# A change to a kernel

A Trainium2 kernel in raw Bass. Each change is traced through the code before it is run; then its result is given, and at the end why.

## The inputs

From the reference program:

~~~python
kernel_name = 'mk_vit_tower_cls_d1_tok_img1024_r4_6b4f64'
~~~

The reference program's inputs, by name, type and shape:

~~~text
x: float32 [16, 3, 96, 96]
cls_tok: float32 [1, 1, 256]
L0_tok_W: float32 [256, 768]
L0_tok_b: float32 [256]
L0_tok_cls_token: float32 [1, 1, 256]
L0_tok_pos_embedding: float32 [1, 37, 256]
L0_attn_wq: float32 [256, 256]
L0_attn_wk: float32 [256, 256]
L0_attn_wv: float32 [256, 256]
L0_attn_wo: float32 [256, 256]
L0_ffn_W1: float32 [1024, 256]
L0_ffn_b1: float32 [1024]
L0_ffn_W2: float32 [256, 1024]
L0_ffn_b2: float32 [256]
L0_ffn_scale: float32 []
~~~

## The kernel

This version passes the check below. Parts that the changes do not touch are left out, as marked.

~~~python
from contextlib import ExitStack
import numpy as np
import concourse.bass as bass
from concourse import mybir
F32 = mybir.dt.float32
F32R = mybir.dt.float32r
ALU = mybir.AluOpType
ACT = mybir.ActivationFunctionType
P = 128
B, CH, IMG, PATCH = 16, 3, 96, 16
NPATCH = (IMG // PATCH) ** 2
S = NPATCH + 2
D = 256
KD = CH * PATCH * PATCH
HID = 1024
EPS = 1e-5
KC, DC, HC = KD // P, D // P, HID // P
HALVES = 2
HB = B // HALVES
HT = HB * S
GROUP_IMAGES = (3, 3, 2)
GH = len(GROUP_IMAGES)
NG = HALVES * GH
GT = max(GROUP_IMAGES) * S
BLOCKS = (P, P, HT - 2 * P)
RANK = 4
PIECES = 3
PK = KC // PIECES
NROWS = 3 + 1 + NPATCH
LO_ROWS = 64
BANK = 512
WARM = 10
OFF_BLOCK = 1e30
C_ID = 0
C_ATT = C_ID + P
C_PM = C_ATT + 3
C_GM = C_PM + HB
C_IM = C_GM + HB
C_SE = C_IM + RANK
C_SP = C_SE + 1
C_IND = C_SP + 1
NCONST = C_IND + GT
# ... lines 43 to 61 left out
def images_of(g):
    return sum(GROUP_IMAGES[:g % GH]), GROUP_IMAGES[g % GH]
def span(g):
    b0, nb = images_of(g)
    return slice(b0 * S, (b0 + nb) * S), nb * S
def build(nc, x_t, w_t, rows, consts, wq, wk, wv_t, wo_t, w1_t, w2_t, b1_t, b2_t, scale, out_t):
    ctx = ExitStack()
    with ctx:
        def sb(name, shape, dt=F32):
            return ctx.enter_context(nc.sbuf_tensor(name, shape, dt))
        def sem(name):
            return ctx.enter_context(nc.semaphore(name))
        scratch = nc.dram_tensor("scratch", [B, D, S], F32, kind="Internal").ap()
# ... lines 75 to 97 left out
        warm = sb("warm", [1, 2])
        warm_in = sb("warm_in", [P, P])
        expo = sb("expo", [GT, 1])
        h = sb("h", [GT, NG, D])
        xn = sb("xn", [GT, NG, D])
# ... lines 103 to 118 left out
        h2 = sb("h2", [GT, NG, D])
        h2T = xT
        x2T = w[:, :, :].rearrange("p k d -> p (k d)")[:, 0:HALVES * DC * HT].rearrange(
            "p (h c t) -> p h c t", h=HALVES, c=DC)
        x2_hi = sb("x2_hi", [P, HALVES, DC, HT], F32R)
        x2_lo = sb("x2_lo", [P, HALVES, DC, HT], F32R)
# ... lines 125 to 127 left out
        ev_raw = sb("ev_raw", [P, D])
        ev_hi = sb("ev_hi", [P, D], F32R)
        ev = sb("ev", [P, HALVES, D], F32R)
        e4 = sb("e4", [P, HALVES, D])
        gm = sb("gm", [P, HALVES, HT])
        even1 = sb("even1", [P, DC, P])
        odd1 = sb("odd1", [P, DC, P])
        even2 = sb("even2", [P, HALVES, DC, P])
        odd2 = sb("odd2", [P, HALVES, DC, RANK * HB])
        outT = tT
        xr_flat = xr[:, :, :, :].rearrange("p h k t -> p (h k t)")
        xh_flat = x_hi[:, :, :, :].rearrange("p h k t -> p (h k t)")
        o2 = [flat[:, HC * HT:HC * HT + len(BLOCKS) * D].rearrange("p (o d) -> p o d", d=D)
# ... lines 141 to 144 left out
        bank = [ctx.enter_context(nc.psum_tensor(f"bank{i}", [P, BANK], F32)) for i in range(8)]
        def tok_bank(g):
            return bank[g % GH]
        def xT_bank(half, c):
            return bank[((3, 4), (1, 2))[half][c]]
        def t_bank(half, c):
            return bank[((5, 6), (3, 4))[half][c]]
        def v_bank(g):
            return bank[(7, 0, 6, 5, 0, 7)[g]]
        def score_bank(g):
            return bank[(3, 4, 5, 1, 2, 6)[g]]
        pT_bank = score_bank
        def oT_bank(g):
            return bank[(7, 0, 6, 5, 3, 4)[g]]
        def o2T_bank(half, c):
            return bank[((3, 4), (2, 6))[half][c]]
        def y_bank(g):
            return bank[(0, 7, 5, 2, 6, 0)[g]]
        def hid_bank(k):
            return bank[(1, 3, 4, 5)[k % 4]]
        def x2T_bank(half, c):
            return bank[((2, 6), (0, 7))[half][c]]
        end_bank = (bank[2], bank[6])
        even_bank, odd_bank = bank[0], bank[7]
# ... lines 169 to 173 left out
        ld_w1, ld_w2, ld_vec = sem("ld_hid_w"), sem("ld_out_w"), sem("ld_vec")
# ... lines 175 to 180 left out
        pe_tok, pe_amat, pe_xT, pe_T, pe_v, pe_s, pe_pT, pe_oT, pe_o2T, pe_y = (
            sem(n) for n in ("pe_tok", "pe_amat", "pe_xT", "pe_T", "pe_v", "pe_s", "pe_pT", "pe_oT", "pe_o2T", "pe_y"))
        pe_x2T, pe_h2T, pe_p, pe_ev, pe_e4, pe_f1, pe_g, pe_out, pe_f2 = (
            sem(n) for n in ("pe_x2T", "pe_h2T", "pe_p", "pe_ev", "pe_e4", "pe_f1", "pe_g", "pe_out", "pe_f2"))
        h_ready, var_ready, rstd_ready, xn_ready, amat_ready, xT_first, xT_second, tT_ready, v_ready = (
            sem(n) for n in ("h_ready", "var_ready", "rstd_ready", "xn_ready", "amat_ready", "xT_first", "xT_second",
                             "tT_ready", "v_ready"))
        sc_ready, exp_ready, pr_ready, pT_ready, oT_ready, o2T_ready, h2_ready = (
            sem(n) for n in ("sc_ready", "exp_ready", "pr_ready", "pT_ready", "oT_ready", "o2T_ready", "h2_ready"))
        x2T_first, x2T_second, x2hi_first, x2hi_second, x2lo_ready, h2T_ready, phi_ready, pm_ready, ev_ready, odd1_ready, even1_ready, even2_ready, odd2_ready, e4_ready, gelu_ready, gs_ready, gm_ready, out_ready = (
            sem(n) for n in ("x2T_first", "x2T_second", "x2hi_first", "x2hi_second", "x2lo_ready", "h2T_ready", "phi_ready", "pm_ready", "ev_ready",
                             "odd1_ready", "even1_ready", "even2_ready", "odd2_ready", "e4_ready",
                             "gelu_ready", "gs_ready", "gm_ready", "out_ready"))
        init_done, dve_chain, warm_ready = sem("init_done"), sem("dve_chain"), sem("warm_ready")
        def factors(half, first, c):
            return x2T[:, half, c, :].rearrange("p (b s) -> p s b", s=S)[:, first:first + 2 * RANK - 1:2, :]
        def inner(t):
            return t.unsqueeze(2).to_broadcast([P, RANK, 4, HB])
        def outer(t):
            return t.unsqueeze(1).to_broadcast([P, RANK, RANK, HB])
        def four(t):
            return t.rearrange("p (i r b) -> p i r b", i=RANK, b=HB)
        block = ctx.enter_context(nc.Block())
        @block.sync
        def _(sync):
# ... lines 206 to 217 left out
            for i in range(PIECES):
                k = slice(PK * i, PK * (i + 1))
                sync.dma_start(xr[:, 1, k, :], x_t[1, :, k, :]).then_inc(ld_x[PIECES + i], 16)
            sync.dma_start(wv_sb[:, :, :], wv_t).then_inc(ld_wv, 16)
            sync.dma_start(w1[:, :, :], w1_t).then_inc(ld_w1, 16)
            sync.dma_start(wo_sb[:, :, :], wo_t).then_inc(ld_wo, 16)
            sync.dma_start(w2[:, :, :], w2_t).then_inc(ld_w2, 16)
            sync.dma_start(b1_sb[:, :], b1_t).then_inc(ld_vec, 16)
            sync.dma_start(b2_sb[:, :], b2_t).then_inc(ld_vec, 16)
            sync.dma_start(scale_sb[:, :], scale.to_broadcast([P, 1])).then_inc(ld_vec, 16)
            for half in range(HALVES):
                for n, (b0, b1) in enumerate(((0, sum(GROUP_IMAGES[:2])), (sum(GROUP_IMAGES[:2]), HB))):
# ... lines 230 to 249 left out
            def powers(n):
                for i in range(GH):
                    t = span(i)[1]
                    pool.wait_ge(var_ready, GH * n + i + 1)
                    nc.gpsimd.tensor_tensor(rstd[0:t, n, i:i + 1], ve[0:t, n, i:i + 1], expo[0:t, 0:1],
                                            ALU.pow).then_inc(rstd_ready, 1)
# ... lines 256 to 269 left out
        def _(act):
            act.wait_ge(init_done, 1)
            nc.scalar.activation(warm[0:1, 0:1], expo[0:1, 0:1], ACT.Exp)
            def x_high(i):
                act.wait_ge(ld_x[i], 16)
                half, k = i // PIECES, slice(PK * (i % PIECES), PK * (i % PIECES + 1))
                nc.scalar.copy(x_hi[:, half, k, :], xr[:, half, k, :]).then_inc(xhi_done, 1)
            def w_high(i):
                for landed in (ld_w0 if i == 0 else ld_w[i:i + 1]):
                    act.wait_ge(landed, 16)
                k = slice(PK * i, PK * (i + 1))
                nc.scalar.copy(w_hi[:, k, :], w[:, k, :]).then_inc(whi_done, 1)
            def h_rows(g):
                n = span(g)[1]
                act.wait_ge(pe_tok, g + 1)
                nc.scalar.copy(h[0:n, g, :], tok_bank(g)[0:n, 0:D]).then_inc(h_ready, 1)
            def move_xT(half):
                act.wait_ge(pe_xT, DC * half + 1)
                nc.scalar.copy(xT[:, half, 0, :], xT_bank(half, 0)[:, 0:HT]).then_inc(xT_first, 1)
            def move_v(g):
                n = span(g)[1]
                act.wait_ge(pe_v, g + 1)
                nc.scalar.copy(v[0:n, g, :], v_bank(g)[0:n, 0:D]).then_inc(v_ready, 1)
            def exps(g):
                n = span(g)[1]
                act.wait_ge(sc_ready, g + 1)
                nc.scalar.activation(pr[0:n, g, 0:n], sc[0:n, g, 0:n], ACT.Exp, bias=negmax[0:n, g:g + 1],
                                     scale=-1.0, accum_out=rsum[0:n, g:g + 1]).then_inc(exp_ready, 1)
            def move_oT(g):
                b0, nb = images_of(g)
                act.wait_ge(pe_oT, g + 1)
                nc.scalar.copy(oT[:, g // GH, b0:b0 + nb, :, :], oT_bank(g)[:, 0:DC * nb * S]
                               .rearrange("p (c b q) -> p b c q", c=DC, b=nb))\
                    .then_inc(oT_ready, 1)
            def move_o2T(half, c):
                act.wait_ge(pe_o2T, DC * half + c + 1)
                nc.scalar.copy(o2T[:, half, c, :], o2T_bank(half, c)[:, 0:HT]).then_inc(o2T_ready, 1)
            def move_x2T(half):
                act.wait_ge(pe_x2T, DC * half + 1)
                nc.scalar.copy(x2_hi[:, half, 0, :], x2T_bank(half, 0)[:, 0:HT]).then_inc(x2hi_first, 1)
                nc.scalar.copy(x2T[:, half, 0, :], x2T_bank(half, 0)[:, 0:HT]).then_inc(x2T_first, 1)
            def first_factors(half):
                act.wait_ge(x2T_first, half + 1)
                act.wait_ge(x2T_second, half + 1)
                if half:
                    act.wait_ge(pe_p, half)
                    act.wait_ge(pe_ev, half)
                for c in range(DC):
                    nc.scalar.copy(four(even1[:, c, :]), inner(factors(half, 1, c))).then_inc(even1_ready, 1)
                for c in range(DC):
                    nc.scalar.copy(four(odd1[:, c, :]), inner(factors(half, 2, c))).then_inc(odd1_ready, 1)
            def move_h2T(half):
                for c in range(DC):
                    act.wait_ge(pe_h2T, DC * half + c + 1)
                    nc.scalar.copy(h2T[:, half, c, :], end_bank[c][:, 0:HT]).then_inc(h2T_ready, 1)
            def p_high(half):
                act.wait_ge(pe_p, half + 1)
                if half:
                    act.wait_ge(pm_ready, half)
                nc.scalar.copy(p_hi[:, :], odd_bank[:, 0:HT]).then_inc(phi_ready, 1)
            def gelus(half, ks):
                for k in ks:
                    act.wait_ge(pe_f1, HC * half + k + 1)
                    if half:
                        act.wait_ge(pe_g, 1)
                    nc.scalar.activation(gr[:, k, :], hid_bank(k)[:, 0:HT], ACT.Gelu,
                                         bias=b1_sb[:, k:k + 1]).then_inc(gelu_ready, 1)
            def w1_high(c):
                act.wait_ge(ld_w1, 16)
                nc.scalar.copy(w1_hi[:, c, :], w1[:, c, :]).then_inc(w1hi_done, 1)
            def w2_high(c):
                act.wait_ge(ld_w2, 16)
                k = slice(4 * c, 4 * c + 4)
                nc.scalar.copy(w2_hi[:, k, :], w2[:, k, :]).then_inc(w2hi_done, 1)
            for i in range(1, PIECES):
                w_high(i)
                x_high(i)
            w_high(0)
            for g in range(GH):
                x_high(PIECES + g)
                h_rows(g)
            act.wait_ge(pe_amat, 1)
            nc.scalar.mul(amat[:, :, :].rearrange("p c d -> p (c d)"), bank[5][:, :], -0.25).then_inc(amat_ready, 1)
            move_xT(0)
            h_rows(3)
            w1_high(0)
            w1_high(1)
            w2_high(0)
            move_v(0)
            for g in range(GH):
                exps(g)
            w2_high(1)
            h_rows(4)
            h_rows(5)
            move_v(1)
            move_oT(0)
            move_v(2)
            move_oT(1)
            move_xT(1)
            move_oT(2)
            move_v(3)
            for g in range(GH, NG):
                exps(g)
            move_v(4)
            move_v(5)
            move_o2T(0, 0)
            nc.scalar.activation(warm[0:1, 1:2], expo[0:1, 0:1], ACT.Gelu)
            for g in range(GH, NG):
                move_oT(g)
            move_x2T(0)
            first_factors(0)
            p_high(0)
            move_o2T(1, 0)
            act.wait_ge(ld_vec, 48)
            gelus(0, range(6))
            move_h2T(0)
            gelus(0, range(6, 7))
            move_h2T(1)
            gelus(0, range(7, HC))
            move_x2T(1)
            first_factors(1)
# ... lines 391 to 393 left out
        def _(dve):
            chained = [0]
            def then(instruction):
                chained[0] += 1
                instruction.then_inc(dve_chain, 1)
                dve.wait_ge(dve_chain, chained[0])
            def w_low(i):
                k = slice(PK * i, PK * (i + 1))
                for landed in (ld_w0 if i == 0 else ld_w[i:i + 1]):
                    dve.wait_ge(landed, 16)
                dve.wait_ge(whi_done, i if i else PIECES)
                nc.vector.tensor_tensor(w_lo[:, k, :], w[:, k, :], w_hi[:, k, :], ALU.subtract).then_inc(wlo_done, 1)
            def x_low(i):
                half, k = i // PIECES, slice(PK * (i % PIECES), PK * (i % PIECES + 1))
                dve.wait_ge(ld_x[i], 16)
                dve.wait_ge(xhi_done, i)
                nc.vector.tensor_tensor(x_lo[:, half, k, :], xr[:, half, k, :], x_hi[:, half, k, :],
                                        ALU.subtract).then_inc(xlo_done, 1)
            def norm_begin(n, rows_, ready, g):
                t, i = span(g)[1], g % GH
                dve.wait_ge(ready, g + 1)
                nc.vector.bn_stats(stats[0:t, n, i, :], rows_[0:t, g, :]).then_inc(dve_chain, 1)
                chained[0] += 1
                return chained[0]
            def norm_end(n, g, stats_written):
                t, i = span(g)[1], g % GH
                dve.wait_ge(dve_chain, stats_written)
                then(nc.vector.bn_aggr(mv[0:t, n, i, :], stats[0:t, n, i, :]))
                nc.vector.tensor_scalar(ve[0:t, n, i:i + 1], mv[0:t, n, i, 1:2], EPS, None, ALU.add)\
                    .then_inc(var_ready, 1)
            def norm_stats(n, rows_, ready, g):
                norm_end(n, g, norm_begin(n, rows_, ready, g))
            def norm_rows(n, rows_, g):
                t, i = span(g)[1], g % GH
                dve.wait_ge(rstd_ready, GH * n + i + 1)
                if n >= HALVES:
                    dve.wait_ge(pe_xT, DC * (n - 1))
                nc.vector.tensor_scalar(xn[0:t, g, :], rows_[0:t, g, :], mv[0:t, n, i, 0:1], rstd[0:t, n, i:i + 1],
                                        ALU.subtract, ALU.mult).then_inc(xn_ready, 1)
            def move_xT(half):
                dve.wait_ge(pe_xT, DC * half + DC)
                nc.vector.tensor_copy(xT[:, half, 1, :], xT_bank(half, 1)[:, 0:HT]).then_inc(xT_second, 1)
            def move_o2T(half, c):
                dve.wait_ge(pe_o2T, DC * half + c + 1)
                nc.vector.tensor_copy(o2T[:, half, c, :], o2T_bank(half, c)[:, 0:HT]).then_inc(o2T_ready, 1)
            def move_T(half):
                for c in range(DC):
                    dve.wait_ge(pe_T, DC * half + c + 1)
                    nc.vector.tensor_copy(tT[:, half, c, :], t_bank(half, c)[:, 0:HT]).then_inc(tT_ready, 1)
            def masked_max(g):
                nb = images_of(g)[1]
                n = nb * S
                dve.wait_ge(pe_s, g + 1)
                nc.vector.tensor_tensor_reduce(
                    out=sc[0:n, g, 0:n].rearrange("p (b k) -> p b k", k=S),
                    in0=score_bank(g)[0:n, 0:n].rearrange("p (b k) -> p b k", k=S),
                    in1=con[0:n, C_ATT:C_ATT + nb].unsqueeze(2).to_broadcast([n, nb, S]),
                    scale=1.0, scalar=3e38, op0=ALU.add, op1=ALU.min,
                    accum_out=negmax[0:n, g:g + 1]).then_inc(sc_ready, 1)
            def softmax_end(g):
                n = span(g)[1]
                dve.wait_ge(exp_ready, g + 1)
                then(nc.vector.reciprocal(rinv[0:n, g:g + 1], rsum[0:n, g:g + 1]))
                nc.vector.tensor_scalar(pr[0:n, g, 0:n], pr[0:n, g, 0:n], rinv[0:n, g:g + 1], None,
                                        ALU.mult).then_inc(pr_ready, 1)
            def move_pT(g):
                n = span(g)[1]
                dve.wait_ge(pe_pT, g + 1)
                nc.vector.tensor_copy(pT[0:n, g, 0:n], pT_bank(g)[0:n, 0:n]).then_inc(pT_ready, 1)
            def residual(g):
                n = span(g)[1]
                dve.wait_ge(pe_y, g + 1)
                nc.vector.tensor_tensor(h2[0:n, g, :], y_bank(g)[0:n, 0:D], h[0:n, g, :], ALU.add)\
                    .then_inc(h2_ready, 1)
            def second_norm(half):
                begun = None
                for g in range(GH * half, GH * (half + 1)):
                    residual(g)
                    if begun is not None:
                        norm_end(2 + half, g - 1, begun)
                    begun = norm_begin(2 + half, h2, h2_ready, g)
                    if g > GH * half:
                        norm_rows(2 + half, h2, g - 1)
                norm_end(2 + half, g, begun)
                norm_rows(2 + half, h2, g)
            def second_T(half):
                dve.wait_ge(pe_x2T, DC * half + DC)
                nc.vector.tensor_copy(x2_hi[:, half, 1, :], x2T_bank(half, 1)[:, 0:HT]).then_inc(x2hi_second, 1)
                nc.vector.tensor_copy(x2T[:, half, 1, :], x2T_bank(half, 1)[:, 0:HT]).then_inc(x2T_second, 1)
            def x2_low(half):
                for c in range(DC):
                    dve.wait_ge((x2T_first, x2T_second)[c], half + 1)
                    nc.vector.tensor_tensor(x2_lo[:, half, c, :], x2T[:, half, c, :], x2_hi[:, half, c, :],
                                            ALU.subtract).then_inc(x2lo_ready, 1)
            def factors_ready(half):
                dve.wait_ge(pe_ev, half + 1)
                then(nc.vector.tensor_scalar(ev_raw[:, :], even_bank[:, 0:D], scale_sb[:, 0:1], None, ALU.mult))
                then(nc.vector.tensor_copy(ev_hi[:, :], ev_raw[:, :]))
                nc.vector.scalar_tensor_tensor(out=ev[:, half, :], in0=ev_raw[:, :],
                                               scalar=con[:, C_SE:C_SE + 1], in1=ev_hi[:, :],
                                               op0=ALU.mult, op1=ALU.subtract).then_inc(ev_ready, 1)
            def second_even(half):
                dve.wait_ge(pe_e4, half + 1)
                for j in range(RANK):
                    rows_ = slice(32 * j, 32 * (j + 1))
                    last = nc.vector.tensor_tensor(
                        e4[rows_, half, :].rearrange("p (i o) -> p i o", i=RANK),
                        even_bank[rows_, j:D:RANK].unsqueeze(1).to_broadcast([32, RANK, D // RANK]),
                        con[rows_, C_IM:C_IM + RANK].unsqueeze(2).to_broadcast([32, RANK, D // RANK]), ALU.mult)
                last.then_inc(e4_ready, 1)
            def projection_parts(half):
                dve.wait_ge(phi_ready, half + 1)
                then(nc.vector.scalar_tensor_tensor(out=p_part[:, :], in0=odd_bank[:, 0:HT],
                                                    scalar=con[:, C_SP:C_SP + 1], in1=p_hi[:, :],
                                                    op0=ALU.mult, op1=ALU.subtract))
                nc.vector.tensor_tensor(
                    pm[:, half, :].rearrange("p (b s) -> p b s", s=S),
                    p_part[:, :].rearrange("p (b s) -> p b s", s=S),
                    con[:, C_PM:C_PM + HB].unsqueeze(2).to_broadcast([P, HB, S]), ALU.mult).then_inc(pm_ready, 1)
            def split_g(half, ks):
                for k in ks:
                    dve.wait_ge(gelu_ready, HC * half + k + 1)
                    if half:
                        dve.wait_ge(pe_out, 1)
                    then(nc.vector.tensor_copy(g_hi[:, k, :], gr[:, k, :]))
                    nc.vector.tensor_tensor(g_lo[:, k, :], gr[:, k, :], g_hi[:, k, :], ALU.subtract)\
                        .then_inc(gs_ready, 1)
# ... lines 521 to 527 left out
            def finish(half):
                for c in range(DC):
                    dve.wait_ge(pe_f2, DC * half + c + 1)
                    dve.wait_ge(h2T_ready, DC * half + c + 1)
                    nc.vector.scalar_tensor_tensor(out=outT[:, half, c, :], in0=end_bank[c][:, 0:HT],
                                                   scalar=b2_sb[:, c:c + 1], in1=h2T[:, half, c, :],
                                                   op0=ALU.add, op1=ALU.add).then_inc(out_ready, 1)
            def w1_low(c):
                dve.wait_ge(w1hi_done, c + 1)
                nc.vector.tensor_tensor(w1_lo[:, c, :], w1[:, c, :], w1_hi[:, c, :], ALU.subtract).then_inc(w1lo_done, 1)
            def w2_low(c):
                k = slice(4 * c, 4 * c + 4)
                dve.wait_ge(w2hi_done, c + 1)
                nc.vector.tensor_tensor(w2_lo[:, k, :], w2[:, k, :], w2_hi[:, k, :], ALU.subtract).then_inc(w2lo_done, 1)
# ... lines 542 to 548 left out
            then(nc.vector.tensor_copy(add_hl[LO_ROWS:LO_ROWS + NROWS, :], add_rows[LO_ROWS:LO_ROWS + NROWS, :]))
            nc.vector.tensor_copy(add_hl[0:NROWS, :], add_rows[0:NROWS, :])
            nc.vector.tensor_tensor(add_hl[LO_ROWS:LO_ROWS + NROWS, :], add_rows[LO_ROWS:LO_ROWS + NROWS, :],
                                    add_hl[LO_ROWS:LO_ROWS + NROWS, :], ALU.subtract).then_inc(rows_done, 1)
            w_low(0)
            x_low(PIECES)
            norm_stats(0, h, h_ready, 0)
            x_low(PIECES + 1)
            norm_stats(0, h, h_ready, 1)
            norm_rows(0, h, 0)
            norm_stats(0, h, h_ready, 2)
            norm_rows(0, h, 1)
            norm_rows(0, h, 2)
            x_low(PIECES + 2)
            move_xT(0)
            norm_stats(1, h, h_ready, 3)
            move_T(0)
            norm_rows(1, h, 3)
            for g in range(GH):
                masked_max(g)
            w1_low(0)
            w1_low(1)
            for g in range(GH):
                softmax_end(g)
            norm_stats(1, h, h_ready, 4)
            norm_rows(1, h, 4)
            for g in range(GH):
                move_pT(g)
            norm_stats(1, h, h_ready, 5)
            norm_rows(1, h, 5)
            w2_low(0)
            move_xT(1)
            move_T(1)
            w2_low(1)
            for g in range(GH, NG):
# ... lines 584 to 591 left out
            x2_low(0)
            dve.wait_ge(ld_vec, 48)
            factors_ready(0)
            projection_parts(0)
            move_o2T(1, 1)
            second_norm(1)
            split_g(0, range(6))
            second_T(1)
            split_g(0, range(6, 7))
            x2_low(1)
            split_g(0, range(7, HC))
            factors_ready(1)
            projection_parts(1)
            second_even(0)
            mask_g(0)
            split_g(1, range(1))
            finish(0)
# ... lines 609 to 613 left out
        def _(pe):
            ident = con[:, C_ID:C_ID + P]
            def three(out, s_hi, s_lo, m_hi, m_lo, start, stop):
                nc.tensor.matmul(out, s_lo, m_hi, start=start, stop=False)
                nc.tensor.matmul(out, s_hi, m_lo, start=False, stop=False)
                return nc.tensor.matmul(out, s_hi, m_hi, start=False, stop=stop)
            def tok_piece(g, i):
                half, (cols, n) = g // GH, span(g)
                for k in range(PK * i, PK * (i + 1)):
                    three(tok_bank(g)[0:n, 0:D], x_hi[:, half, k, cols], x_lo[:, half, k, cols],
                          w_hi[:, k, :], w_lo[:, k, :], k == 0, False)
            def tok_rows(g):
                n = span(g)[1]
                pe.wait_ge(rows_done, 1)
                nc.tensor.matmul(tok_bank(g)[0:n, 0:D], ind[:, 0:n], add_hl[:, :], start=False, stop=True)\
                    .then_inc(pe_tok, 1)
            def tok_group(g, pieces=range(PIECES)):
                pe.wait_ge(h_ready, g - GH + 1)
                pe.wait_ge(wlo_done, PIECES)
                for i in pieces:
                    pe.wait_ge(xlo_done, PIECES + i)
                    tok_piece(g, i)
                if PIECES - 1 in pieces:
                    tok_rows(g)
            def to_T(rows_, half, c, out, done, ready=None, before=0):
                for g in range(half * GH, (half + 1) * GH):
                    cols, n = span(g)
                    if ready is not None:
                        pe.wait_ge(ready, before + g + 1)
                    last = nc.tensor.transpose(out[:, cols], rows_[0:n, g, P * c:P * (c + 1)], ident[0:n, 0:n])
                last.then_inc(done, 1)
            def x_T(half):
                if half:
                    pe.wait_ge(h_ready, NG)
                for c in range(DC):
                    to_T(xn, half, c, xT_bank(half, c), pe_xT, xn_ready)
            def t_T(half):
                pe.wait_ge(amat_ready, 1)
                if half:
                    pe.wait_ge(pT_ready, 2)
                for k in range(DC):
                    pe.wait_ge((xT_first, xT_second)[k], half + 1)
                    for c in range(DC):
                        last = nc.tensor.matmul(t_bank(half, c)[:, 0:HT], amat[:, k, P * c:P * (c + 1)],
                                                xT[:, half, k, :], start=k == 0, stop=k == DC - 1)
                        if k == DC - 1:
                            last.then_inc(pe_T, 1)
            def values(g):
                half, (cols, n) = g // GH, span(g)
                pe.wait_ge(ld_wv, 16)
                if g:
                    pe.wait_ge(*((h_ready, 4), (tT_ready, DC), (pT_ready, GH), (oT_ready, 2), (oT_ready, 1))[g - 1])
                for k in range(DC):
                    last = nc.tensor.matmul(v_bank(g)[0:n, 0:D], xT[:, half, k, cols], wv_sb[:, k, :],
                                            start=k == 0, stop=k == DC - 1)
                last.then_inc(pe_v, 1)
            def scores(g):
                half, (cols, n) = g // GH, span(g)
                pe.wait_ge(tT_ready, DC * (half + 1))
                if half:
                    pe.wait_ge(oT_ready, GH)
                for k in range(DC):
                    last = nc.tensor.matmul(score_bank(g)[0:n, 0:n], tT[:, half, k, cols], xT[:, half, k, cols],
                                            start=k == 0, stop=k == DC - 1)
                last.then_inc(pe_s, 1)
            def attend_T(g):
                n = span(g)[1]
                pe.wait_ge(pr_ready, g + 1)
                nc.tensor.transpose(pT_bank(g)[0:n, 0:n], pr[0:n, g, 0:n], ident[0:n, 0:n]).then_inc(pe_pT, 1)
            def attend(g):
                n = span(g)[1]
                pe.wait_ge(pT_ready, g + 1)
                pe.wait_ge(v_ready, g + 1)
                pe.wait_ge(*((v_ready, 1), (v_ready, 2), (v_ready, 3), (v_ready, 4), (o2T_ready, DC), (o2T_ready, DC))[g])
                for c in range(DC):
                    last = nc.tensor.matmul(oT_bank(g)[:, c * n:(c + 1) * n], v[0:n, g, P * c:P * (c + 1)],
                                            pT[0:n, g, 0:n], start=True, stop=True)
                last.then_inc(pe_oT, 1)
            def o2_T(half):
                pe.wait_ge(*((tT_ready, DC * HALVES), (x2T_first, 1))[half])
                if half:
                    pe.wait_ge(x2T_second, 1)
                pe.wait_ge(ld_o[half], 32)
                for c in range(DC):
                    for i, n in enumerate(BLOCKS):
                        last = nc.tensor.transpose(o2T_bank(half, c)[:, P * i:P * i + n],
                                                   o2[half][0:n, i, P * c:P * (c + 1)], ident[0:n, 0:n])
                    last.then_inc(pe_o2T, 1)
            def project(g):
                half, (cols, n) = g // GH, span(g)
                pe.wait_ge(ld_wo, 16)
                pe.wait_ge(o2T_ready, DC * (half + 1))
                pe.wait_ge(*((v_ready, 5), (v_ready, 6), (oT_ready, 4), (o2T_ready, DC * HALVES),
                             (o2T_ready, DC * HALVES), (ev_ready, 1))[g])
                for k in range(DC):
                    last = nc.tensor.matmul(y_bank(g)[0:n, 0:D], o2T[:, half, k, cols], wo_sb[:, k, :],
                                            start=k == 0, stop=k == DC - 1)
                last.then_inc(pe_y, 1)
            def x2_T(half):
                if half:
                    pe.wait_ge(ev_ready, 1)
                    pe.wait_ge(pm_ready, 1)
                else:
                    pe.wait_ge(pT_ready, NG)
                for c in range(DC):
                    to_T(xn, half, c, x2T_bank(half, c), pe_x2T, xn_ready, NG)
            def h2_T(half):
                if half:
                    pe.wait_ge(h2_ready, NG)
                    pe.wait_ge(h2T_ready, DC)
                else:
                    pe.wait_ge(h2_ready, 5)
                for c in range(DC):
                    to_T(h2, half, c, end_bank[c], pe_h2T)
            def first_even_rows(half):
                pe.wait_ge(even1_ready, DC * (half + 1))
                pe.wait_ge(*((h2_ready, 1), (x2T_first, 2))[half])
                for c in range(DC):
                    last = nc.tensor.transpose(even_bank[:, P * c:P * (c + 1)], even1[:, c, :], ident)
                last.then_inc(pe_ev, 1)
            def projection(half):
                pe.wait_ge(x2T_second, half + 1)
                pe.wait_ge(odd1_ready, DC * (half + 1))
                pe.wait_ge(*((h2_ready, GH), (pm_ready, 1))[half])
                for c in range(DC):
                    last = nc.tensor.matmul(odd_bank[:, 0:HT], odd1[:, c, :], x2T[:, half, c, :],
                                            start=c == 0, stop=c == DC - 1)
                last.then_inc(pe_p, 1)
            def second_even_rows(half):
                pe.wait_ge(even2_ready, DC * (half + 1))
                pe.wait_ge(ev_ready, HALVES)
                for c in range(DC):
                    last = nc.tensor.transpose(even_bank[:, P * c:P * (c + 1)], even2[:, half, c, :], ident)
                last.then_inc(pe_e4, 1)
            def hidden_high(half, k):
                pe.wait_ge(w1lo_done, DC)
                pe.wait_ge(x2hi_first, half + 1)
                if k >= 4:
                    pe.wait_ge(gelu_ready, HC * half + k - 3)
                elif half:
                    pe.wait_ge(gelu_ready, HC - 3 + k)
                else:
                    pe.wait_ge(*((pT_ready, 4), (oT_ready, 5), (oT_ready, NG), (h2_ready, GH))[k])
                cols = slice(P * k, P * (k + 1))
                for c in range(DC):
                    if c:
                        pe.wait_ge(x2hi_second, half + 1)
                    for part in (w1_lo, w1_hi):
                        nc.tensor.matmul(hid_bank(k)[:, 0:HT], part[:, c, cols], x2_hi[:, half, c, :],
                                         start=c == 0 and part is w1_lo, stop=False)
            def hidden_low(half, k):
                for c in range(DC):
                    pe.wait_ge(x2lo_ready, DC * half + c + 1)
                    nc.tensor.matmul(hid_bank(k)[:, 0:HT], w1_hi[:, c, P * k:P * (k + 1)], x2_lo[:, half, c, :],
                                     start=False, stop=False)
            def hidden_low_rank(half, k):
                i, c = k // 2, k % 2
                pe.wait_ge(pm_ready, half + 1)
                pe.wait_ge(ev_ready, half + 1)
                nc.tensor.matmul(hid_bank(k)[:, 0:HT], ev[32 * i:32 * (i + 1), half, P * c:P * (c + 1)],
                                 pm[32 * i:32 * (i + 1), half, :], start=False, stop=True).then_inc(pe_f1, 1)
            def output(half, k, cs):
                pe.wait_ge(*((h2T_ready, DC * HALVES), (out_ready, DC))[half])
                pe.wait_ge(w2lo_done, k // 4 + 1)
                pe.wait_ge(gs_ready, HC * half + k + 1)
                for c in cs:
                    cols = slice(P * c, P * (c + 1))
                    last = three(end_bank[c][:, 0:HT], w2_hi[:, k, cols], w2_lo[:, k, cols], g_hi[:, k, :],
                                 g_lo[:, k, :], k == 0, False)
                return last
            def hidden_on_odd(half):
                pe.wait_ge(gelu_ready, HC * (half + 1))
                pe.wait_ge(odd2_ready, DC * (half + 1))
                pe.wait_ge(pm_ready, HALVES)
                for c in range(DC):
                    for j in range(RANK):
                        last = nc.tensor.matmul(odd_bank[32 * j:32 * (j + 1), 0:HT], odd2[:, half, c, :],
                                                gr[:, DC * j + c, :], start=c == 0, stop=c == DC - 1)
                last.then_inc(pe_g, 1)
            def output_low_rank(half, cs):
                pe.wait_ge(gm_ready, half + 1)
                pe.wait_ge(e4_ready, half + 1)
                for c in cs:
                    nc.tensor.matmul(end_bank[c][:, 0:HT], e4[:, half, P * c:P * (c + 1)], gm[:, half, :],
                                     start=False, stop=True).then_inc(pe_f2, 1)
            def hidden(half, k):
                hidden_high(half, k)
                hidden_low(half, k)
                hidden_low_rank(half, k)
            pe.wait_ge(warm_ready, 1)
            for _ in range(WARM):
                nc.tensor.matmul(bank[7][:, 0:P], warm_in[:, :], warm_in[:, :], start=True, stop=True)
            for k in range(PK):
                pe.wait_ge(ld_w0[k], 16)
                pe.wait_ge(ld_x0[k], 16)
                for g in range(GH):
                    cols, n = span(g)
                    nc.tensor.matmul(tok_bank(g)[0:n, 0:D], xr[:, 0, k, cols], w[:, k, :], start=k == 0, stop=False)
# ... lines 812 to 819 left out
            pe.wait_ge(ld_con, 16)
            for c in range(DC):
                for k in range(DC):
                    last = nc.tensor.matmul(bank[5][:, D * c:D * (c + 1)], wq_sb[:, k, P * c:P * (c + 1)],
                                            wk_sb[:, k, :], start=k == 0, stop=k == DC - 1)
            last.then_inc(pe_amat, 1)
            tok_group(3, range(2))
            x_T(0)
            tok_group(3, range(2, PIECES))
            t_T(0)
            values(0)
            for g in range(GH):
                scores(g)
            tok_group(4)
            tok_group(5, range(2))
            for g in range(GH):
                attend_T(g)
            tok_group(5, range(2, PIECES))
            values(1)
            attend(0)
            values(2)
            attend(1)
            x_T(1)
            attend(2)
            t_T(1)
            values(3)
            for g in range(GH, NG):
                scores(g)
            values(4)
            values(5)
            for g in range(GH, NG):
                attend_T(g)
            o2_T(0)
            attend(3)
            for g in range(GH):
                project(g)
            attend(4)
            attend(5)
            x2_T(0)
            hidden_high(0, 0)
            hidden_high(0, 1)
            first_even_rows(0)
            projection(0)
            hidden_high(0, 2)
            hidden_high(0, 3)
            o2_T(1)
            for k in range(4):
                hidden_low(0, k)
            for k in range(4):
                hidden_low_rank(0, k)
            for g in range(GH, NG):
                project(g)
            hidden(0, 4)
            hidden(0, 5)
            h2_T(0)
            hidden(0, 6)
            h2_T(1)
            hidden(0, 7)
            x2_T(1)
            for k in range(4):
                output(0, k, range(DC))
            first_even_rows(1)
            projection(1)
            for k in range(4, HC):
                last = output(0, k, range(DC))
            last.then_inc(pe_out, 1)
            second_even_rows(0)
            hidden_on_odd(0)
            hidden(1, 0)
            output_low_rank(0, range(DC))
            for k in range(1, HC):
                hidden(1, k)
            for k in range(6):
                output(1, k, range(DC))
            second_even_rows(1)
            hidden_on_odd(1)
            for c in range(DC):
# ... lines 897 to 899 left out
def kernel(x, cls_tok, L0_tok_W, L0_tok_b, L0_tok_cls_token, L0_tok_pos_embedding, L0_attn_wq, L0_attn_wk,
# ... lines 901 to 903 left out
    def chunks(a):
        a = np.asarray(a)
        return np.ascontiguousarray(a.reshape(-1, P, a.shape[1]).transpose(1, 0, 2))
# ... lines 907 to 923 left out
    args = [nc.dram_tensor(k, a.shape, mybir.dt.from_np(a.dtype), kind="ExternalInput").ap() for k, a in arrays.items()]
    out_t = nc.dram_tensor("out_t", (DC, P, B * S), F32, kind="ExternalOutput").ap()
# ... lines 926 to 929 left out
~~~

## The check

Each version is built for the chip and then run in the instruction-level simulator with its race detector on. The run must end, and the outputs must be finite and agree with the reference within bounds. A version can fail by a data race, a semaphore race, a deadlock, NaN or inf, wrong values, a read of memory that it has not written, or a refusal by the build. The simulator fills memory that was never written with NaN and refuses most reads of bytes that still belong to an earlier tile.

## Change 1, to the kernel above

~~~diff
--- before.py
+++ after.py
@@ -30,6 +30,7 @@
 LO_ROWS = 64
 BANK = 512
 WARM = 10
+KEEP = 3
 OFF_BLOCK = 1e30
 C_ID = 0
 C_ATT = C_ID + P
@@ -150,7 +151,7 @@
         def t_bank(half, c):
             return bank[((5, 6), (3, 4))[half][c]]
         def v_bank(g):
-            return bank[(7, 0, 6, 5, 0, 7)[g]]
+            return bank[(7, 0, 6, 5, 0, 1)[g]]
         def score_bank(g):
             return bank[(3, 4, 5, 1, 2, 6)[g]]
         pT_bank = score_bank
@@ -345,23 +346,26 @@
                 w_high(i)
                 x_high(i)
             w_high(0)
-            for g in range(GH):
-                x_high(PIECES + g)
-                h_rows(g)
+            x_high(PIECES)
+            h_rows(0)
+            h_rows(1)
+            x_high(PIECES + 1)
+            h_rows(2)
+            x_high(PIECES + 2)
             act.wait_ge(pe_amat, 1)
             nc.scalar.mul(amat[:, :, :].rearrange("p c d -> p (c d)"), bank[5][:, :], -0.25).then_inc(amat_ready, 1)
             move_xT(0)
             h_rows(3)
             w1_high(0)
-            w1_high(1)
-            w2_high(0)
-            move_v(0)
             for g in range(GH):
                 exps(g)
+            move_v(0)
+            w1_high(1)
+            h_rows(4)
+            move_v(1)
+            w2_high(0)
             w2_high(1)
-            h_rows(4)
             h_rows(5)
-            move_v(1)
             move_oT(0)
             move_v(2)
             move_oT(1)
@@ -371,17 +375,19 @@
             for g in range(GH, NG):
                 exps(g)
             move_v(4)
+            move_o2T(0, 0)
+            move_oT(3)
+            nc.scalar.activation(warm[0:1, 1:2], expo[0:1, 0:1], ACT.Gelu)
             move_v(5)
-            move_o2T(0, 0)
-            nc.scalar.activation(warm[0:1, 1:2], expo[0:1, 0:1], ACT.Gelu)
-            for g in range(GH, NG):
-                move_oT(g)
+            move_oT(4)
             move_x2T(0)
+            move_oT(5)
             first_factors(0)
             p_high(0)
+            act.wait_ge(ld_vec, 48)
+            gelus(0, range(3))
             move_o2T(1, 0)
-            act.wait_ge(ld_vec, 48)
-            gelus(0, range(6))
+            gelus(0, range(3, 6))
             move_h2T(0)
             gelus(0, range(6, 7))
             move_h2T(1)
@@ -472,9 +478,9 @@
                     if begun is not None:
                         norm_end(2 + half, g - 1, begun)
                     begun = norm_begin(2 + half, h2, h2_ready, g)
-                    if g > GH * half:
-                        norm_rows(2 + half, h2, g - 1)
+                norm_rows(2 + half, h2, g - 2)
                 norm_end(2 + half, g, begun)
+                norm_rows(2 + half, h2, g - 1)
                 norm_rows(2 + half, h2, g)
             def second_T(half):
                 dve.wait_ge(pe_x2T, DC * half + DC)
@@ -552,28 +558,28 @@
                                     add_hl[LO_ROWS:LO_ROWS + NROWS, :], ALU.subtract).then_inc(rows_done, 1)
             w_low(0)
             x_low(PIECES)
-            norm_stats(0, h, h_ready, 0)
+            begun = [norm_begin(0, h, h_ready, g) for g in range(2)]
+            norm_end(0, 0, begun[0])
+            norm_end(0, 1, begun[1])
+            norm_stats(0, h, h_ready, 2)
+            for g in range(GH):
+                norm_rows(0, h, g)
+            move_xT(0)
             x_low(PIECES + 1)
-            norm_stats(0, h, h_ready, 1)
-            norm_rows(0, h, 0)
-            norm_stats(0, h, h_ready, 2)
-            norm_rows(0, h, 1)
-            norm_rows(0, h, 2)
             x_low(PIECES + 2)
-            move_xT(0)
+            move_T(0)
             norm_stats(1, h, h_ready, 3)
-            move_T(0)
-            norm_rows(1, h, 3)
             for g in range(GH):
                 masked_max(g)
+            norm_rows(1, h, 3)
             w1_low(0)
-            w1_low(1)
             for g in range(GH):
                 softmax_end(g)
             norm_stats(1, h, h_ready, 4)
-            norm_rows(1, h, 4)
             for g in range(GH):
                 move_pT(g)
+            norm_rows(1, h, 4)
+            w1_low(1)
             norm_stats(1, h, h_ready, 5)
             norm_rows(1, h, 5)
             w2_low(0)
@@ -595,11 +601,10 @@
             projection_parts(0)
             move_o2T(1, 1)
             second_norm(1)
-            split_g(0, range(6))
+            split_g(0, range(2))
             second_T(1)
-            split_g(0, range(6, 7))
+            split_g(0, range(2, HC))
             x2_low(1)
-            split_g(0, range(7, HC))
             factors_ready(1)
             projection_parts(1)
             second_even(0)
@@ -635,18 +640,19 @@
                     tok_piece(g, i)
                 if PIECES - 1 in pieces:
                     tok_rows(g)
-            def to_T(rows_, half, c, out, done, ready=None, before=0):
+            def to_T(rows_, half, out, done, ready=None, before=0):
                 for g in range(half * GH, (half + 1) * GH):
                     cols, n = span(g)
                     if ready is not None:
                         pe.wait_ge(ready, before + g + 1)
-                    last = nc.tensor.transpose(out[:, cols], rows_[0:n, g, P * c:P * (c + 1)], ident[0:n, 0:n])
-                last.then_inc(done, 1)
+                    for c in range(DC):
+                        last = nc.tensor.transpose(out[c][:, cols], rows_[0:n, g, P * c:P * (c + 1)], ident[0:n, 0:n])
+                        if g == (half + 1) * GH - 1:
+                            last.then_inc(done, 1)
             def x_T(half):
                 if half:
                     pe.wait_ge(h_ready, NG)
-                for c in range(DC):
-                    to_T(xn, half, c, xT_bank(half, c), pe_xT, xn_ready)
+                to_T(xn, half, [xT_bank(half, c) for c in range(DC)], pe_xT, xn_ready)
             def t_T(half):
                 pe.wait_ge(amat_ready, 1)
                 if half:
@@ -662,7 +668,7 @@
                 half, (cols, n) = g // GH, span(g)
                 pe.wait_ge(ld_wv, 16)
                 if g:
-                    pe.wait_ge(*((h_ready, 4), (tT_ready, DC), (pT_ready, GH), (oT_ready, 2), (oT_ready, 1))[g - 1])
+                    pe.wait_ge(*((h_ready, 4), (tT_ready, DC), (pT_ready, GH), (oT_ready, 2), (pT_ready, 4))[g - 1])
                 for k in range(DC):
                     last = nc.tensor.matmul(v_bank(g)[0:n, 0:D], xT[:, half, k, cols], wv_sb[:, k, :],
                                             start=k == 0, stop=k == DC - 1)
@@ -703,7 +709,7 @@
                 half, (cols, n) = g // GH, span(g)
                 pe.wait_ge(ld_wo, 16)
                 pe.wait_ge(o2T_ready, DC * (half + 1))
-                pe.wait_ge(*((v_ready, 5), (v_ready, 6), (oT_ready, 4), (o2T_ready, DC * HALVES),
+                pe.wait_ge(*((v_ready, 5), (oT_ready, 1), (oT_ready, 4), (o2T_ready, DC * HALVES),
                              (o2T_ready, DC * HALVES), (ev_ready, 1))[g])
                 for k in range(DC):
                     last = nc.tensor.matmul(y_bank(g)[0:n, 0:D], o2T[:, half, k, cols], wo_sb[:, k, :],
@@ -715,16 +721,14 @@
                     pe.wait_ge(pm_ready, 1)
                 else:
                     pe.wait_ge(pT_ready, NG)
-                for c in range(DC):
-                    to_T(xn, half, c, x2T_bank(half, c), pe_x2T, xn_ready, NG)
+                to_T(xn, half, [x2T_bank(half, c) for c in range(DC)], pe_x2T, xn_ready, NG)
             def h2_T(half):
                 if half:
                     pe.wait_ge(h2_ready, NG)
                     pe.wait_ge(h2T_ready, DC)
                 else:
                     pe.wait_ge(h2_ready, 5)
-                for c in range(DC):
-                    to_T(h2, half, c, end_bank[c], pe_h2T)
+                to_T(h2, half, end_bank, pe_h2T)
             def first_even_rows(half):
                 pe.wait_ge(even1_ready, DC * (half + 1))
                 pe.wait_ge(*((h2_ready, 1), (x2T_first, 2))[half])
@@ -753,7 +757,7 @@
                 elif half:
                     pe.wait_ge(gelu_ready, HC - 3 + k)
                 else:
-                    pe.wait_ge(*((pT_ready, 4), (oT_ready, 5), (oT_ready, NG), (h2_ready, GH))[k])
+                    pe.wait_ge(*((v_ready, NG), (oT_ready, 5), (oT_ready, NG), (h2_ready, GH))[k])
                 cols = slice(P * k, P * (k + 1))
                 for c in range(DC):
                     if c:
@@ -800,9 +804,11 @@
                 hidden_high(half, k)
                 hidden_low(half, k)
                 hidden_low_rank(half, k)
+            def keep_clock(products):
+                for _ in range(products):
+                    nc.tensor.matmul(bank[1][:, 0:P], warm_in[:, :], warm_in[:, :], start=True, stop=True)
             pe.wait_ge(warm_ready, 1)
-            for _ in range(WARM):
-                nc.tensor.matmul(bank[7][:, 0:P], warm_in[:, :], warm_in[:, :], start=True, stop=True)
+            keep_clock(WARM)
             for k in range(PK):
                 pe.wait_ge(ld_w0[k], 16)
                 pe.wait_ge(ld_x0[k], 16)
@@ -823,19 +829,18 @@
                     last = nc.tensor.matmul(bank[5][:, D * c:D * (c + 1)], wq_sb[:, k, P * c:P * (c + 1)],
                                             wk_sb[:, k, :], start=k == 0, stop=k == DC - 1)
             last.then_inc(pe_amat, 1)
-            tok_group(3, range(2))
+            tok_group(3, range(1))
             x_T(0)
-            tok_group(3, range(2, PIECES))
             t_T(0)
-            values(0)
+            tok_group(3, range(1, PIECES))
             for g in range(GH):
                 scores(g)
+            values(0)
             tok_group(4)
-            tok_group(5, range(2))
+            values(1)
             for g in range(GH):
                 attend_T(g)
-            tok_group(5, range(2, PIECES))
-            values(1)
+            tok_group(5)
             attend(0)
             values(2)
             attend(1)
@@ -846,30 +851,31 @@
             for g in range(GH, NG):
                 scores(g)
             values(4)
-            values(5)
             for g in range(GH, NG):
                 attend_T(g)
             o2_T(0)
             attend(3)
             for g in range(GH):
                 project(g)
+            values(5)
             attend(4)
+            keep_clock(KEEP)
+            x2_T(0)
             attend(5)
-            x2_T(0)
             hidden_high(0, 0)
             hidden_high(0, 1)
             first_even_rows(0)
             projection(0)
             hidden_high(0, 2)
             hidden_high(0, 3)
-            o2_T(1)
             for k in range(4):
                 hidden_low(0, k)
             for k in range(4):
                 hidden_low_rank(0, k)
+            o2_T(1)
+            hidden(0, 4)
             for g in range(GH, NG):
                 project(g)
-            hidden(0, 4)
             hidden(0, 5)
             h2_T(0)
             hidden(0, 6)
@@ -883,11 +889,18 @@
             for k in range(4, HC):
                 last = output(0, k, range(DC))
             last.then_inc(pe_out, 1)
+            for k in range(4):
+                hidden_high(1, k)
+                hidden_low(1, k)
             second_even_rows(0)
             hidden_on_odd(0)
-            hidden(1, 0)
+            hidden_low_rank(1, 0)
+            hidden_low_rank(1, 1)
+            hidden_low_rank(1, 2)
+            hidden_low_rank(1, 3)
+            hidden(1, 4)
             output_low_rank(0, range(DC))
-            for k in range(1, HC):
+            for k in range(5, HC):
                 hidden(1, k)
             for k in range(6):
                 output(1, k, range(DC))
~~~

### Trace

1. The hunks in diff order.
   - `KEEP = 3` is added.
   - `v_bank(5)` moves from bank 7 to bank 1.
   - ACT's opening interleaves `x_high` and `h_rows` differently. Its middle moves `exps`, `move_v`, `w1_high`, `w2_high` and `h_rows(4)`.
   - ACT's later part orders `move_o2T(0,0)`, `move_oT(3)`, `move_v(5)`, `move_oT(4)`, `move_x2T(0)`, `move_oT(5)`, and splits `gelus(0, …)` around `move_o2T(1,0)`.
   - DVE: `second_norm` delays `norm_rows`; the opening order changes; `split_g(0, …)` is divided at 2.
   - PE: `to_T` loops over c inside g, into two banks.
   - PE waits: `values(5)` waits `(pT_ready, 4)`, `project(1)` waits `(oT_ready, 1)`, and `hidden_high(0,0)` waits `(v_ready, NG)`.
   - `keep_clock` writes `bank[1][:, 0:P]`, replaces the bank 7 warmup, and is called again with 3 products after `attend(4)`.
   - PE order: `tok_group`, `values`, `attend`, `o2_T(1)`, `project` and the half-1 `hidden` pieces move.

2. Warmup in bank 1. Ten products precede the first `tok_bank(1)` matmul on the same engine. That matmul has `start=k == 0`, so it overwrites. The Trainium skill (PSUM page) says matmuls start and complete in program order and PSUM writes land in issue order. `warm_in` is still guarded by `pe.wait_ge(warm_ready, 1)`. The first call closes.

3. Does the opening deadlock?
   - ACT runs `x_high(3)`, `h_rows(0)`, `h_rows(1)`, `x_high(4)`, `h_rows(2)`, `x_high(5)`.
   - DVE's `x_low(3)` waits `xhi_done` 3, reached after x_high(1), (2), (3). `norm_begin` for 0 and 1 waits `h_ready` 1 and 2.
   - PE's `tok_group(3, range(1))` waits `h_ready` 1 and `xlo_done` 3. `x_T(0)` waits `xn_ready` 1..3, and DVE reaches those before `move_xT(0)`.
   - `x_low(4)` and `x_low(5)` come after `move_xT(0)`, which needs only `pe_xT` 2. PE then runs `t_T(0)` and pieces 1 and 2 of tok 3.
   - The open accumulation is in bank 0, while x_T uses 3, 4 and t_T uses 5, 6. No cycle, no shared bank. Some of the first tok lines are left out.

4. DVE chain values. The two `norm_begin` calls add two `dve_chain` increments. `norm_end(0, 0, begun[0])` waits for the first. The `then` inside waits for the full count, so the later wait for `begun[1]` is also covered. In `second_norm`, the last trip has g = 2, and `norm_rows` takes 0, then (after `norm_end` of 2) 1 and 2. Each waits `rstd_ready` at `GH * n + i + 1`, so each group is normalised once and in order.

5. `to_T`: with g == 2 (or 5), c = 0 then c = 1 each do `last.then_inc(done, 1)`. Two increments per call remain, and the c = 0 one follows all bank-0-of-the-pair transposes in PE order. `move_xT` at 1 and 2 keeps its meaning, as do `pe_x2T` and `pe_h2T`.

6. Middle part.
   - `scores(0..2)` use 3, 4, 5 after `tT_ready` 2. DVE reaches `move_T(0)` before needing `h_ready` 4.
   - `values(1)` in bank 0 waits `(h_ready, 4)`, the reader of tok 3. ACT's `h_rows(4)` needs `pe_tok` 5, issued before values(1); `move_v(1)` then needs `pe_v` 2.
   - DVE's `norm_stats(1, …, 4)` needs h_ready 5, available before PE blocks in `attend_T`. `w1_low(1)` needs `w1hi_done` 2, which ACT gives after exps and `move_v(0)`. `norm_stats(…, 5)` needs tok 5, issued after `attend_T(0..2)`, whose `pr_ready` comes from the earlier `softmax_end`. The order advances.

7. `project(1)` in bank 7: with `v_bank(5)` gone, bank 7 was last used by `oT_bank(0)`, read by `move_oT(0)`. `(oT_ready, 1)` closes it. `project(2)` in bank 5 needs `oT_ready` 4. ACT reaches `move_oT(3)` after `move_v(4)` and `move_o2T(0,0)`, whose producers precede it on PE. `values(5)` follows on PE, and `move_v(5)` follows `move_oT(3)` on ACT, so no cycle.

8. `values(5)` writing bank 1: previous contents are scores 3 and then pT 3. `(pT_ready, 4)` means DVE copied pT 3 out, and DVE's earlier score read precedes it. The write side is sound. The next planned tenant, `hid_bank(0)`, is guarded by `(v_ready, NG)` = 6.

9. Is there a tenant between them? The PE order is:
   `values(5)`
   `attend(4)`
   `keep_clock(KEEP)`
   `x2_T(0)`
   The call issues three `nc.tensor.matmul(bank[1][:, 0:P], warm_in[:, :], warm_in[:, :], start=True, stop=True)` with no wait inside. Values(5) has put rows 0:76, columns 0:256 in bank 1 (group 5 has 2 images, n = 2·38 = 76). The reader is ACT: `act.wait_ge(pe_v, g + 1)` with 6, then `nc.scalar.copy(v[0:n, g, :], v_bank(g)[0:n, 0:D])`, then `v_ready` 6.

10. Could `attend(4)` order the two? Its waits are `(pT_ready, 5)`, `(v_ready, 5)` and `(o2T_ready, DC)`. `v_ready` 5 is given by `move_v(4)`, ahead of `move_v(5)` on ACT. `pT_ready` comes from DVE, which does not wait on v 5. `o2T_ready` 2 comes from `move_o2T(0,0)` and (0,1), also before. None implies `v_ready` 6, and the first wait for 6 is in `attend(5)`, which stands after keep_clock. The products overwrite columns 0:128 of bank 1 while ACT's copy is unordered with them: the same bytes, and the same bank in the same quadrants. The Trainium skill (PSUM page) says the chip does not arbitrate a TensorE write against a ScalarE read there. If the products win, v 5 is also wrong.

11. Remaining places.
   - `x2_T(0)` uses 2 and 6 after `pT_ready` 6. ACT's `move_x2T(0)` before `move_oT(5)` matches PE's x2_T(0) before attend(5).
   - `o2_T(1)` in 2 and 6 waits `x2T_first` and `x2T_second`. `move_o2T(1,0)` after three gelus needs `pe_f1` 3, issued earlier. `hidden(0,4)` waits `gelu_ready` 1.
   - `split_g(0, range(2))` then `second_T(1)` needs `x2_T(1)`, which needs `hidden(0,7)` and gelu 4, with no dependence on later splits.
   - `hidden_high(1, 0..3)` wait gelu 5..8. `hidden(1,4)` waits gelu 9, whose `pe_f1` 9 and `pe_g` come earlier on PE. `output_low_rank(0)` waits on `mask_g(0)`, left out in part but issued before `split_g(1)`. No cycle is printed.

12. Weighing: nothing printed stops the run before the second `keep_clock`. There the write to bank 1 and `move_v(5)`'s read have no ordering on any schedule. Wrong values would be a consequence, met later than the detector's report. The forecast is a data race in bank 1.

Verdict before the run: it fails with a data race (chance of passing: 3 in 100).

### Result

The version failed with a data race.

~~~text
PsumBankConflict: PSUM bank conflict (core 0): Activation READ(bank1) and the earlier PE WRITE(bank1) both use PSUM bank 1, partitions 0-31, and nothing orders them: the earlier instruction is PE instruction #191 and engine Activation is only synchronized with PE instructions through #186.
Prior Instruction I-948 :  PE Matmult out=[dt.float32@bank1_set:[[512, 128], [1, 128]]] in=[dt.float32@warm_in_set:[[128, 128], [1, 128]], dt.float32@warm_in_set:[[128, 128], [1, 128]]] start_tensor_calc=True stop_tensor_calc=True tile_size=(128, 128) tile_position=(0, 0) 
Current Instruction I-220 : ACT TensorCopy wait:S[pe_v]>=6 out=[dt.float32@v_set+1280:[[1536, 76], [1, 256]]] in=[dt.float32@bank1_set:[[512, 76], [1, 256]]]  update:S[v_ready]++1
~~~

## Trying a fix

Step 10 found it. The message's PE write #191 is the third `keep_clock(KEEP)` product; #186 is the last matmul of `values(5)`, reached through `pe_v` 6, with `attend(4)`'s two matmuls between. ACT I-220 is `move_v(5)`. The products need `v_ready` 6 first.

~~~diff
--- before.py
+++ after.py
@@ -860,4 +860,5 @@
             values(5)
             attend(4)
+            pe.wait_ge(v_ready, NG)
             keep_clock(KEEP)
             x2_T(0)
~~~

`v_ready` 6 comes only from the end of `move_v(5)`, so bank 1 is read before the three products overwrite it. The new risk is a cycle: ACT needs `pe_o2T` 1, `pe_oT` 4 and `pe_v` 6 on its way there, all issued before this wait, and `move_oT(4)` stands behind `move_v(5)`. `hidden_high(0, 0)` then follows on PE in bank 1. The later reordering, run here past the fault for the first time, and the left-out lines remain the main doubt. Chance of passing: 88 in 100.

The patched version passed the check.

The pass confirms that one wait on `v_ready` 6 clears the race and that no deadlock follows; the patched version was not run on a chip. The patch cures the fault. It gives up an overlap: `x2_T(0)`, which uses banks 2 and 6, now also stands behind ACT's copy of v 5. By the printed code, the call could instead follow `attend(5)`, which already demands `v_ready` 6; no run tested that.

## Why change 1 failed

The rule comes from the message and the Trainium skill (PSUM page): two engines that use one bank and quadrant must be ordered by semaphore. That page says the chip does not arbitrate, raises `PSUM_COLLISION` and returns wrong data to readers, so a chip is at risk too whenever the copy and the products overlap, and also where the products land before the copy and overwrite v 5; not run on one.

The original kernel had no mid-stream filler products, kept v 5 in bank 7, and guarded its reuse with `(v_ready, 6)` in `project(1)`.

The trace in hindsight. The forecast was right. Steps 9 and 10 decided it. Step 3 rested partly on left-out opening matmuls and step 11 on the partly hidden `mask_g`. The patched version keeps the rest of the change as it was and adds one wait, so its pass supports the findings on deadlock and bank reuse in steps 3, 6, 7, 8 and 11, for the change as a whole and not for each hunk alone.

To carry over. When matmuls are inserted mid-stream, filler ones included, list the earlier ACT and DVE accesses of the bank and quadrants they write, those of a new tenant included, and find a wait, ahead of them on PE, that covers each.
